# A change to a kernel

A Trainium2 kernel in raw Bass. Each change is traced through the code before it is run; then its result is given, and at the end why.

## The inputs

The reference program's inputs, by name, type and shape:

~~~text
x: float32 [6250, 128]
src: int32 [200000]
dst: int32 [200000]
L0_gnn_w: float32 [256, 128]
L0_gnn_a: float32 [128, 1]
L1_gnn_W: float32 [128, 128]
L1_gnn_A_left: float32 [4, 32, 1]
L1_gnn_A_right: float32 [4, 32, 1]
L1_gnn_residual_projection: float32 [128, 128]
~~~

## The kernel

This version passes the check below. Parts that the changes do not touch are left out, as marked.

~~~python
from contextlib import ExitStack
import concourse.bass as bass
from concourse import mybir
F32 = mybir.dt.float32
BF16 = mybir.dt.bfloat16
I32 = mybir.dt.int32
U32 = mybir.dt.uint32
ALU = mybir.AluOpType
ACT = mybir.ActivationFunctionType
AX = mybir.AxisListType
RMAX = bass.bass_isa.ReduceOp.max
P = 128
C = 128
HEADS = 4
# ... lines 15 to 23 left out
W_T = 36
WIN = P * W_T
STEP = 64
class Stage(ExitStack):
# ... lines 28 to 30 left out
    def semaphore(self, name):
# ... lines 32 to 39 left out
class Chain:
    def __init__(self, eng, sem, per=0):
        self.eng, self.sem, self.per, self.n, self.base, self.it = eng, sem, per, 0, 0, None
    def enter(self, it):
        self.base, self.n, self.it = self.n, 0, it
    def leave(self, iters):
        assert self.n == self.per, (self.n, self.per)
        self.n, self.it, self.base = self.base + self.per * iters, None, 0
    def mark(self, ins):
        self.n += 1
        ins.then_inc(self.sem, 1)
        return self.n
    def wait(self, n):
# ... lines 53 to 63 stand in the diff
GX = 7
R_BYTES = 4 * P
CHUNK = 7
def bin_windows(nc, k, PQ, rows, wide_rows, src_rows, X, src, dst):
    NB, RING, E = NBK, 3, dst.shape[0]
    LANE_G, BLK_G, SUB_B, SUB_T, SPREADS = 8, 7, 7, 6, 4
    HALF, LATE = W_T // 2, 8
    EARLY = W_T - LATE
    SAME, FIRST = 37 * W_T, 2
    F32R = mybir.dt.float32r
    with Stage(nc) as ctx:
        def sb(name, shape, dt=F32):
            return ctx.enter_context(nc.sbuf_tensor(f"bin_{name}", shape, dt))
        def ps(name, shape, dt=F32):
            return ctx.enter_context(nc.psum_tensor(f"bin_{name}", shape, dt))
        s = {n: ctx.semaphore("bin_" + n) for n in (
            "keyed", "chain", "spread", "key_spread", "onehot", "same", "base", "base_summed", "picked", "ranked",
            "rank_summed", "rank_spread", "away", "lanes", "late_lanes", "payload", "slots", "raw", "turned", "bytes", "x_turned",
            "x_in_sbuf", "const", "product", "high", "rest", "low")}
        stored = [ctx.semaphore(f"bin_stored{h}") for h in range(2)]
# ... lines 84 to 89 left out
        away, block_of = sb("away", [P, CHUNK, W_T], I32), sb("block_of", [P, CHUNK, W_T], I32)
# ... lines 91 to 103 left out
        slots_ps = ps("slots", [P, 512])[:, 0:2 * NB]
        turned = ps("turned", [P, 1024], BF16)[0:2 * NB, 0:P]
# ... lines 106 to 110 left out
        with nc.Block() as block:
# ... lines 112 to 138 left out
            def _(dve):
                ch = Chain(dve, s["chain"])
                def place_keys(c, some, arrived, times):
                    at, count = slice(c * CHUNK + some.start, c * CHUNK + some.stop), some.stop - some.start
# ... lines 143 to 145 left out
                    ch.link(nc.vector.tensor_tensor(away[:, some], from_dst, k.thr_i[:, at].unsqueeze(2).to_broadcast([P, count, W_T]),
                                                    ALU.subtract))
                    ch.link(nc.vector.tensor_scalar(from_src, from_src, P - 1, None, ALU.bitwise_and))
                    nc.vector.tensor_scalar(k.slo[:, at], from_src, 1.0, None, ALU.add)
                    nc.vector.tensor_scalar(k.dlo[:, at], away[:, some], 1.0, None, ALU.add)
                    ch.link(nc.vector.tensor_scalar(from_dst, away[:, some], 7, None, ALU.arith_shift_right))
                    nc.vector.scalar_tensor_tensor(out=k.key[:, at], in0=from_dst, scalar=200.0, in1=block_of[:, some], op0=ALU.mult,
# ... lines 153 to 180 left out
                def sum_rank(n):
                    if n >= 2:
                        dve.wait_ge(s["rank_spread"], n - 1)
                        dve.wait_ge(s["away"], n - 1)
                    dve.wait_ge(s["ranked"], n + 1)
                    nc.vector.tensor_reduce(rank_sum[:, n % 2, :], rank_ps, AX.X, ALU.add).then_inc(s["rank_summed"], 1)
                def place(n):
                    if n >= 1:
                        dve.wait_ge(s["slots"], n)
# ... lines 190 to 201 left out
                nc.vector.tensor_scalar(negated[:], k.ident[:], -1.0, None, ALU.mult).then_inc(s["const"], 1)
# ... lines 203 to 220 left out
            def _(pe):
# ... lines 222 to 256 left out
                def fill(n):
# ... lines 258 to 264 left out
                    ins.then_inc(s["slots"], 1)
                def turn(n):
                    pe.wait_ge(s["raw"], n + 1)
                    if n >= 1:
                        pe.wait_ge(s["bytes"], n)
                    nc.tensor.transpose(turned, raw[:, n % 2, :], k.ident_b[:]).then_inc(s["turned"], 1)
# ... lines 271 to 276 left out
                def project(n):
                    pe.wait_ge(s["x_in_sbuf"], n + 1)
                    if n >= 2:
                        pe.wait_ge(s["low"], n - 1)
                    nc.tensor.matmul(prod[:, n % 2, 0:2 * C], xt[:, n % 2, :], k.w0, start=True, stop=False, skip_group_check=True
                                     ).then_inc(s["product"], 1)
                def take_off(n):
                    if n == 0:
                        pe.wait_ge(s["const"], 1)
                    pe.wait_ge(s["high"], n + 1)
                    nc.tensor.matmul(prod[:, n % 2, 0:2 * C], negated[:], PQ[:, n, 0, :], start=False, stop=True, skip_group_check=True
                                     ).then_inc(s["rest"], 1)
                for n in range(-2, NB + 1):
# ... lines 290 to 298 left out
                    if n >= 1:
                        turn(n - 1)
# ... lines 301 to 303 left out
            def _(act):
                def spread_key(n):
                    if n == 0 or n == FIRST:
                        act.wait_ge(s["keyed"], 1 + n // FIRST)
                    elif n % CHUNK == 0:
# ... lines 309 to 311 left out
                    for a in range(3):
                        ins = nc.scalar.copy(wide[:, n % SPREADS, a], k.placed[:, a, n, :].unsqueeze(2).to_broadcast([P, W_T, BLK_G]))
# ... lines 314 to 316 left out
                    nc.scalar.copy(key_b, k.key[:, n, :].unsqueeze(2).to_broadcast([P, W_T, HALF])).then_inc(s["key_spread"], 1)
                def take_base(n):
# ... lines 319 to 321 left out
                    nc.scalar.copy(base_sum[:], base_ps).then_inc(s["base_summed"], 1)
                def measure_ranks(n):
# ... lines 324 to 328 left out
                    ins.then_inc(s["away"], 1)
                def place_late(n):
                    act.wait_ge(s["away"], n + 1)
                    if n >= 1:
                        act.wait_ge(s["slots"], n)
                    nc.scalar.activation(lanes[:, EARLY:W_T], far[:], ACT.Relu, scale=-1.0, bias=k.one_col[:]).then_inc(s["late_lanes"], 1)
                def spread_rank(n):
# ... lines 336 to 338 left out
                    nc.scalar.copy(rank_b[:, 0:EARLY], rank_sum[:, n % 2, 0:EARLY].unsqueeze(2).to_broadcast([P, EARLY, LANE_G])
                                   ).then_inc(s["rank_spread"], 1)
                def take_raw(n):
                    if n >= 2:
                        act.wait_ge(s["turned"], n - 1)
                    act.wait_ge(s["slots"], n + 1)
                    if n == 0:
                        act.wait_ge(s["const"], 1)
                    nc.scalar.activation(k.SL[:, :, n, 0:NB], slots_ps.rearrange("p (a b) -> p a b", a=2), ACT.Identity, bias=minus_one[:])
                    nc.scalar.copy(raw[:, n % 2, :], slots_ps).then_inc(s["raw"], 1)
                def take_bytes(n):
                    act.wait_ge(s["turned"], n + 1)
                    if n >= 2:
                        act.wait_ge(stored[n % 2], 80 * (n // 2))
                    nc.scalar.copy(as_rows[0:2 * NB, n % 2, :], turned)
                    nc.scalar.copy(as_bytes[0:2 * NB, n % 2, :], turned).then_inc(s["bytes"], 1)
                def take_x(n):
# ... lines 356 to 358 left out
                    nc.scalar.copy(xt[:, n % 2, :], xps).then_inc(s["x_in_sbuf"], 1)
                def take_high(n):
                    act.wait_ge(s["product"], n + 1)
                    nc.scalar.copy(PQ[:, n, 0, :], prod[:, n % 2, 0:2 * C]).then_inc(s["high"], 1)
                def take_low(n):
                    act.wait_ge(s["rest"], n + 1)
                    nc.scalar.copy(PQ[:, n, 1, :], prod[:, n % 2, 0:2 * C]).then_inc(s["low"], 1)
                spread_key(0)
                for n in range(-2, NB + 1):
# ... lines 368 to 379 left out
                    if 0 <= n < NB:
                        take_low(n)
# ... lines 382 to 385 left out
                    if 0 <= n + 1 < NB:
                        take_high(n + 1)
def score_edges(nc, k, PQ, rows, e0, den_out, flag, edges):
    NB, PER = NBK, 13
    R = PAIRS * PER
    HOTS, EARLY = 3, 3
    F32R = mybir.dt.float32r
    def of(r):
        pair, step = divmod(r, PER)
        return pair, step, 4 * step, (4 if step < PER - 1 else 1), (2 if pair < PAIRS - 1 else 1)
    def group_of(pair, j):
        return pair * 7 + j
    def steps_of(pair):
        return pair * PER
    with Stage(nc) as ctx:
        def sb(name, shape, dt=F32):
            return ctx.enter_context(nc.sbuf_tensor(f"sc_{name}", shape, dt))
# ... lines 403 to 409 stand in the diff
        away = k.spare_away.rearrange("p (a n l) -> p a n l", n=2, l=P)
        hot = sb("onehot", [P, HOTS, 4, 2, 2, P], F32R)
        zl = sb("leaky", [P, 2, 2, 1024])
        dots = sb("dots", [P, 512])
        ohs = sb("lane_onehot", [P, 2, GX, P], BF16)
        lane_pairs = sb("lane_pairs", [P, 2, 2, NB, 2], BF16)
        ep = k.spare_parts.rearrange("p (h o b q) -> p h o b q", h=2, o=2, q=3)
        rest = sb("rest", [P, 2, NB])
        spread = sb("a_spread", [P, 7 * SCORE_COLS])
        zeros = sb("zeros", [P, 3 * NB], BF16)
        count = sb("lane_count", [P, 2])
        halves = (slice(0, PAIRS), slice(PAIRS, NB))
# ... lines 422 to 426 left out
        def bytes_of(r):
            pair, step, b0, w, nw = of(r)
            at = step % 2 * 4 * R_BYTES
            chunk = got[:, group_of(pair, step // 2) % 2, at:at + w * R_BYTES]
            return chunk.rearrange("p (b a n l) -> p b a n l", a=2, n=2, l=P)
        def late_steps(r):
            pair, step = divmod(r, PER)
            return pair * (PER - 1) + min(step, PER - 1)
        def last_group_step(pair, j):
            return steps_of(pair) + (2 * j + 1 if j < 6 else 12)
# ... lines 437 to 442 stand in the diff
                for pair in range(PAIRS):
                    for j in range(7):
                        g = group_of(pair, j)
                        w = 8 if j < 6 else 1
                        if g >= 2:
                            sp.wait_ge(s["hot"], last_group_step(*divmod(g - 2, 7)) + 1)
                            sp.wait_ge(s["away"], late_steps(last_group_step(*divmod(g - 2, 7)) + 1))
                        to = got[:, g % 2, 0:w * R_BYTES]
                        of_rows = rows[pair, 16 * j:16 * j + 2 * w]
                        if pair == PAIRS - 1:
# ... lines 453 to 459 left out
            def _(dve):
                ch = Chain(dve, s["chain"])
                def make(r):
                    pair, step, b0, w, nw = of(r)
                    g = group_of(pair, step // 2)
                    if r >= HOTS:
                        dve.wait_ge(s["z"], r - HOTS + 1)
                    dve.wait_ge(loaded[g % 2], 16 * (g // 2 + 1))
                    early = min(w, EARLY)
                    nc.vector.tensor_scalar(hot[:, r % HOTS, 0:early, :, 0:nw, :], bytes_of(r)[:, 0:early, :, 0:nw, :],
                                            k.part1[:, 0:1], None, ALU.is_equal).then_inc(s["hot"], 1)
                def leaky(r):
                    pair, step, b0, w, nw = of(r)
                    g = group_of(pair, step // 2)
                    dve.wait_ge(s["positive"], r + 1)
                    z = zps[:, r % 2].rearrange("p (b n l) -> p b n l", n=2, l=P)[:, 0:w, 0:nw, :]
# ... lines 476 to 490 stand in the diff
                    if c >= 2:
                        dve.wait_ge(s["added"], c - 1)
                    if i == 0:
                        dve.wait_ge(s["staged"], pair + 1)
                    compare_lanes(nc, k, ohs[:, c % 2], lane_pairs[:, pair % 2, o, b0:b0 + GX, :]).then_inc(s["lane_hot"], 1)
                nc.vector.memset(zeros[:], 0.0)
                ch.link(nc.vector.memset(spread[:], 0.0))
                nc.vector.tensor_copy(spread[:, 0:6 * (SCORE_COLS + 1) + 1:SCORE_COLS + 1], k.a_col[:].to_broadcast([P, 7]))
                nc.vector.memset(den_out[:, NB:], 1.0).then_inc(s["const"], 1)
                def has_edge(h):
                    rows = halves[h].stop - halves[h].start
                    return ohs[:].rearrange("p h i l -> p (h i l)")[:, 0:rows * NB].rearrange("p (a b) -> p a b", b=NB)
                def find_edges(h):
                    if h >= 1:
                        dve.wait_ge(s["counted"], h)
                    ch.link(nc.vector.tensor_scalar(has_edge(h), k.SLs[:, halves[h], 0:NB], 0.0, None, ALU.is_ge))
                def count_edges(h):
                    nc.vector.tensor_reduce(count[:, h:h + 1], has_edge(h).rearrange("p a b -> p (a b)"), AX.X, ALU.add
                                            ).then_inc(s["counted"], 1)
                def compare_count():
# ... lines 511 to 518 stand in the diff
                        leaky(r - 1)
                    if r in (4, 8):
                        find_edges(r // 4 - 1)
                    if r in (6, 10):
# ... lines 523 to 534 stand in the diff
            def _(pe):
                def gather(r):
                    pair, step, b0, w, nw = of(r)
                    pe.wait_ge(s["hot"], r + 1)
                    if r >= 2:
                        pe.wait_ge(s["leaky"], r - 1)
                    z = zps[:, r % 2].rearrange("p (b n l) -> p b n l", n=2, l=P)
                    for u in range(0, w, 2):
                        v = min(2, w - u)
                        if u + v > EARLY:
                            pe.wait_ge(s["late_hot"], late_steps(r + 1))
                        for b in range(u, u + v):
                            for q in range(2):
                                nc.tensor.matmul(z[:, b, 0:nw, :], PQ[:, b0 + b, q, 0:C], hot[:, r % HOTS, b, 0, 0:nw, :],
                                                 start=(b == u and q == 0), stop=False)
                        for n in range(nw):
                            for q in range(2):
                                ins = nc.tensor.matmul(z[:, u:u + v, n, :], PQ[:, 2 * pair + n, q, C:2 * C], hot[:, r % HOTS, u:u + v, 1, n, :],
                                                       start=False, stop=(n == nw - 1 and q == 1))
                    ins.then_inc(s["z"], 1)
                def dot(pair, j):
                    g = group_of(pair, j)
                    pe.wait_ge(s["leaky"], last_group_step(pair, j) + 1)
                    if j == 0 and pair >= 2:
                        pe.wait_ge(s["kept"], pair - 1)
                    for q in range(4 if j < 6 else 1):
                        zu = zl[:, g % 2, q // 2, q % 2 * 512:(q % 2 + 1) * 512].rearrange("p (b n l) -> p b n l", n=2, l=P)
                        to = dps[32 * q:32 * q + 32, pair % 2, :].rearrange("p (b n l) -> p b n l", n=2, l=P)
                        v, nw = (2 if j < 6 else 1), (2 if pair < PAIRS - 1 else 1)
                        ins = nc.tensor.matmul(to[:, 0:v, 0:nw, :], spread[:, j * SCORE_COLS:(j + 1) * SCORE_COLS], zu[:, 0:v, 0:nw, :],
                                               start=(j == 0), stop=(j == (6 if q == 0 else 5)))
                    ins.then_inc(s["dotted"], 1)
                def turn(pair):
                    pe.wait_ge(s["kept"], pair + 1)
                    if pair >= 1:
                        pe.wait_ge(s["exp"], pair)
                    for c in range(4):
                        ins = nc.tensor.transpose(tps[:, c, :], dots[:, c * P:(c + 1) * P], k.ident[:])
                    ins.then_inc(s["turned"], 1)
                def add(pair, i):
                    c = pair * DEN + i
                    o, b0 = den_items(pair)[i]
                    pe.wait_ge(s["lane_hot"], c + 1)
                    if i == 0:
                        pe.wait_ge(s["parts"], pair + 1)
                    for b in range(GX):
                        at = 3 * (b0 + b)
                        ins = nc.tensor.matmul(nps[:, at:at + 3], ohs[:, c % 2, b, :], ep[:, pair % 2, o, b0 + b, :],
# ... lines 583 to 589 stand in the diff
                        pe.wait_ge(s["counted"], 2)
                        nc.tensor.matmul(cps, k.ones[:], count[:, 0:1], start=True, stop=False)
                        nc.tensor.matmul(cps, k.ones[:], count[:, 1:2], start=False, stop=True).then_inc(s["count_summed"], 1)
                    if r == 18:
                        pe.wait_ge(s["flagged"], 1)
                        nc.tensor.matmul(nps[:, 0:3 * NB], k.ident_b[:], zeros[:], start=True, stop=False).then_inc(s["opened"], 1)
# ... lines 596 to 609 stand in the diff
                def make(r):
                    pair, step, b0, w, nw = of(r)
                    g, c = group_of(pair, step // 2), late_steps(r)
                    act.wait_ge(loaded[g % 2], 16 * (g // 2 + 1))
                    if c >= 1:
                        act.wait_ge(s["late_hot"], c)
                    nc.scalar.activation(away[:, :, 0:nw, :], bytes_of(r)[:, EARLY, :, 0:nw, :], ACT.Abs,
                                         bias=k.part_neg[:, 0:1]).then_inc(s["away"], 1)
                    if r >= HOTS:
                        act.wait_ge(s["z"], r - HOTS + 1)
                    act.wait_ge(s["away"], c + 1)
                    nc.scalar.activation(hot[:, r % HOTS, EARLY, :, 0:nw, :], away[:, :, 0:nw, :], ACT.Relu,
                                         bias=k.one_col[:, 0:1], scale=-1.0).then_inc(s["late_hot"], 1)
                def positive(r):
                    pair, step, b0, w, nw = of(r)
                    g = group_of(pair, step // 2)
                    act.wait_ge(s["z"], r + 1)
                    if step % 2 == 0 and g >= 2:
                        act.wait_ge(s["dotted"], g - 1)
                    z = zps[:, r % 2].rearrange("p (b n l) -> p b n l", n=2, l=P)[:, 0:w, 0:nw, :]
                    y = zl[:, g % 2, step % 2].rearrange("p (b n l) -> p b n l", n=2, l=P)[:, 0:w, 0:nw, :]
                    nc.scalar.activation(y, z, ACT.Relu, scale=1.0 - ALPHA).then_inc(s["positive"], 1)
                def keep(pair):
                    act.wait_ge(s["dotted"], (pair + 1) * 7)
                    if pair >= 1:
                        act.wait_ge(s["turned"], pair)
                    nc.scalar.copy(dots[:], dps[:, pair % 2, :]).then_inc(s["kept"], 1)
                def exponent(pair):
                    act.wait_ge(s["turned"], pair + 1)
                    for o in range(2 if pair < PAIRS - 1 else 1):
                        t = tps[:].rearrange("p (u o) r -> p u o r", o=2)
                        for u in range(2):
                            nc.scalar.activation(
                                e0[:, 2 * pair + o, u:48:2].rearrange("p (j q) -> p j q", q=4),
# ... lines 644 to 649 stand in the diff
                    nw = 2 if pair < PAIRS - 1 else 1
                    nc.scalar.copy(lane_pairs[:, pair % 2, 0:nw], k.SL[:, 0, 2 * pair:2 * pair + nw, 0:NB].unsqueeze(3)
# ... lines 652 to 669 stand in the diff
                                   k.iota_b[:].rearrange("p (u v) -> p u v", v=2).unsqueeze(1).to_broadcast(pairs),
                                   lanes.unsqueeze(2).to_broadcast(pairs), ALU.is_equal)
def layer0_sums(nc, k, parts, xs, den, src_rows, e0, X, S, mean_var):
    NB, PER = NBK, NBK // GX
    R = NB * PER
    RING, LOADS, SPLIT = 3, 4, 4
    BY_SCALAR = (2, 4, 6)
    F32R = mybir.dt.float32r
    with Stage(nc) as ctx:
        def sb(name, shape, dt=F32):
            return ctx.enter_context(nc.sbuf_tensor(f"l0_{name}", shape, dt))
        def ps(name, shape, dt=F32):
            return ctx.enter_context(nc.psum_tensor(f"l0_{name}", shape, dt))
        s = {n: ctx.semaphore("l0_" + n) for n in (
            "chain", "scaled", "scaled_late", "part_high", "part_rest", "part_middle", "part_low",
            "hot", "staged", "lane", "lane_wide", "gathered", "messages", "late_messages", "high", "low", "added", "taken", "summed", "stats")}
# ... lines 686 to 688 left out
        hot = sb("src_onehot", [P, RING, GX, P], BF16)
# ... lines 690 to 703 left out
        with nc.Block() as block:
            @block.sync
            def _(sp):
                for u in range(R):
                    n, g = divmod(u, PER)
                    if u >= LOADS:
                        sp.wait_ge(s["hot"], u - LOADS + 1)
# ... lines 711 to 713 left out
            def _(dve):
                ch = Chain(dve, s["chain"])
# ... lines 716 to 718 left out
                def part_rest(c):
                    wait_scaled(dve, c)
                    dve.wait_ge(s["part_high"], c + 1)
                    nc.vector.tensor_tensor(xs[:, chunk(c), :], xs[:, chunk(c), :], parts[:, chunk(c), 0, :], ALU.subtract
                                            ).then_inc(s["part_rest"], 1)
                def part_low(c):
                    dve.wait_ge(s["part_middle"], c + 1)
                    nc.vector.tensor_tensor(parts[:, chunk(c), 2, :], xs[:, chunk(c), :], parts[:, chunk(c), 1, :], ALU.subtract
                                            ).then_inc(s["part_low"], 1)
                def make(u):
# ... lines 729 to 731 left out
                    nc.vector.tensor_scalar(hot[:, u % RING].rearrange("p i l -> p (i l)"), got[:, u % LOADS], k.part1[:, 0:1],
                                            None, ALU.is_equal).then_inc(s["hot"], 1)
                def weigh(t):
                    n, g = divmod(t, PER)
                    dve.wait_ge(s["gathered"], t + 1)
                    if t >= 2:
                        dve.wait_ge(s["low"], t - 1)
                    nc.vector.tensor_tensor(msg[:, t % 2, 0:SPLIT], gps[:, t % 2, 0:SPLIT * P].rearrange("p (i c) -> p i c", i=SPLIT),
                                            e0[:, n, g * GX:g * GX + SPLIT].unsqueeze(2).to_broadcast([P, SPLIT, C]), ALU.mult
                                            ).then_inc(s["messages"], 1)
                def take_low(t):
                    dve.wait_ge(s["high"], t + 1)
                    nc.vector.tensor_tensor(halves[:, t % 2, :, 1, :], msg[:, t % 2, 0:SPLIT], halves[:, t % 2, :, 0, :], ALU.subtract
                                            ).then_inc(s["low"], 1)
                def take(n):
                    dve.wait_ge(s["added"], (n + 1) * PER)
# ... lines 748 to 755 left out
                def find_lanes(t):
                    n, g = divmod(t, PER)
                    if t >= 2:
                        dve.wait_ge(s["lane_wide"], t - 1)
                    if g == 0:
                        dve.wait_ge(s["staged"], n + 1)
# ... lines 762 to 766 left out
                part_rest(0)
                for t in range(-2, R):
# ... lines 769 to 771 left out
                    if c < PER:
                        part_rest(c)
# ... lines 774 to 781 left out
                    if t >= 0:
                        take_low(t)
# ... lines 784 to 798 left out
            def _(pe):
                def gather(t):
                    n, g = divmod(t, PER)
                    pe.wait_ge(s["hot"], t + 1)
# ... lines 803 to 812 left out
                def add_up(t):
# ... lines 814 to 821 left out
                    pe.wait_ge(s["low"], t + 1)
# ... lines 823 to 827 left out
                    ins.then_inc(s["added"], 1)
# ... lines 829 to 834 left out
            def _(act):
# ... lines 836 to 839 left out
                def part_high(c):
                    wait_scaled(act, c)
                    nc.scalar.copy(parts[:, chunk(c), 0, :], xs[:, chunk(c), :]).then_inc(s["part_high"], 1)
                def part_middle(c):
                    act.wait_ge(s["part_rest"], c + 1)
                    nc.scalar.copy(parts[:, chunk(c), 1, :], xs[:, chunk(c), :]).then_inc(s["part_middle"], 1)
                def widen(t):
                    act.wait_ge(s["lane"], t + 1)
                    if t >= 2:
                        act.wait_ge(s["added"], t - 1)
                    nc.scalar.copy(lane_wide[:, t % 2], lane[:, t % 2]).then_inc(s["lane_wide"], 1)
                def weigh_late(t):
                    n, g = divmod(t, PER)
                    act.wait_ge(s["gathered"], t + 1)
                    if t >= 2:
                        act.wait_ge(s["added"], t - 1)
# ... lines 856 to 860 left out
                def take_high(t):
                    act.wait_ge(s["messages"], t + 1)
                    nc.scalar.copy(halves[:, t % 2, :, 0, :], msg[:, t % 2, 0:SPLIT]).then_inc(s["high"], 1)
                def stage(n):
                    if n >= 2:
                        act.wait_ge(s["lane"], (n - 1) * PER)
                    nc.scalar.copy(lane_pairs[:, n % 2], k.SL[:, 1, n, 0:NB].unsqueeze(2).to_broadcast([P, NB, 2])
                                   ).then_inc(s["staged"], 1)
                stage(0)
                act.wait_ge(s["chain"], 2)
# ... lines 871 to 891 left out
def norm_and_project(nc, k, X, mean_var, hp, R):
    NB, PER = NBK, 3
    HW, W = C + 2 * HEADS, 2 * C + 2 * HEADS
    G = -(-NB // PER)
    with Stage(nc) as ctx:
        def sb(name, shape, dt=F32):
            return ctx.enter_context(nc.sbuf_tensor(f"np_{name}", shape, dt))
        def ps(name, shape):
            return ctx.enter_context(nc.psum_tensor(f"np_{name}", shape, F32))
# ... lines 901 to 903 left out
        xt, rest = sb("turned", [P, 2, PER, C]), sb("rest", [P, 2, PER, HW])
# ... lines 905 to 911 left out
        with nc.Block() as block:
            @block.vector
            def _(dve):
# ... lines 915 to 919 left out
                def take_rest(g):
                    dve.wait_ge(s["high"], g + 1)
                    if g >= 2:
                        dve.wait_ge(s["low"], g - 1)
                    nc.vector.tensor_tensor(rest[:, g % 2, 0:count(g), :], product(g), hp[:, blocks(g), 0, :], ALU.subtract
                                            ).then_inc(s["rest"], 1)
                def take_low(g):
                    dve.wait_ge(s["middle"], g + 1)
                    nc.vector.tensor_tensor(hp[:, blocks(g), 2, :], rest[:, g % 2, 0:count(g), :], hp[:, blocks(g), 1, :],
                                            ALU.subtract).then_inc(s["low"], 1)
# ... lines 930 to 943 left out
            def _(pe):
                def turn(g):
                    pe.wait_ge(s["normed"], g + 1)
                    if g >= 2:
                        pe.wait_ge(s["turned_in_sbuf"], g - 1)
                    for i in range(count(g)):
                        ins = nc.tensor.transpose(tps[:, g % 2, i * C:(i + 1) * C], X[:, g * PER + i, :], k.ident[:])
                    ins.then_inc(s["turned"], 1)
                def multiply(g):
                    pe.wait_ge(s["turned_in_sbuf"], g + 1)
                    if g >= 2:
                        pe.wait_ge(s["rest"], g - 1)
                        pe.wait_ge(s["kept"], g - 1)
# ... lines 957 to 967 left out
            def _(act):
                def take_turned(g):
                    act.wait_ge(s["turned"], g + 1)
# ... lines 971 to 974 left out
                def take_high(g):
                    act.wait_ge(s["product"], g + 1)
                    nc.scalar.copy(hp[:, blocks(g), 0, :], product(g)).then_inc(s["high"], 1)
                def keep(g):
                    nc.scalar.copy(R[:, blocks(g), :], rps[:, g % 2, 0:count(g) * C].rearrange("p (i c) -> p i c", c=C)
                                   ).then_inc(s["kept"], 1)
                def take_middle(g):
                    act.wait_ge(s["rest"], g + 1)
                    nc.scalar.copy(hp[:, blocks(g), 1, :], rest[:, g % 2, 0:count(g), :]).then_inc(s["middle"], 1)
                act.wait_ge(s["chain"], 1)
# ... lines 985 to 992 left out
def layer1(nc, k, hp, wide_rows, spare, X, S, den4):
    NB, PER, AHEAD = NBK, NBK // GX, 9
    R = NB * PER
    RING, LOADS = AHEAD + 2, 3
    CW, HP, FIRST = C + HEADS, 3 * HEADS, 28
    SPLIT, F32R = 3, mybir.dt.float32r
    with Stage(nc) as ctx:
        def sb(name, shape, dt=F32):
            return ctx.enter_context(nc.sbuf_tensor(f"l1_{name}", shape, dt))
        def ps(name, shape, dt=F32):
            return ctx.enter_context(nc.psum_tensor(f"l1_{name}", shape, dt))
# ... lines 1004 to 1008 left out
        hot = sb("onehot", [P, RING + 2, GX, P], BF16)
        src_hot, dst_hot = hot[:, 0:2], hot[:, 2:]
        win, absent = sb("lane_pairs", [P, 2, NB, 2], BF16), sb("absent", [P, NB])
        parts, score, weight = sb("score_parts", [P, NB, HEADS]), sb("score", [P, 2, NB, HEADS]), sb("weight", [P, 2, NB, HEADS])
# ... lines 1013 to 1019 left out
        with nc.Block() as block:
            @block.sync
            def _(sp):
                for u in range(R):
                    b, g = divmod(u, PER)
                    if u >= LOADS:
                        sp.wait_ge(s["hot"], u - LOADS + 1)
# ... lines 1027 to 1030 left out
            def _(dve):
                ch = Chain(dve, s["chain"])
                def make(u):
# ... lines 1034 to 1038 left out
                    at, to = u % 2, 2 + u % RING
                    nc.vector.tensor_scalar(hot[:, at:to + 1:to - at].rearrange("p a i l -> p a (i l)"), got[:, u % LOADS],
                                            k.part1[:, 0:1], None, ALU.is_equal).then_inc(s["hot"], 1)
                def find_top(b):
                    dve.wait_ge(s["staged"], b + 1)
                    dve.wait_ge(s["scored"], (b + 1) * PER)
                    if b >= 2:
                        dve.wait_ge(s["exp"], b - 1)
# ... lines 1047 to 1063 left out
                def weigh(t):
                    b, g = divmod(t, PER)
                    dve.wait_ge(s["gathered"], t + 1)
                    if g == 0:
                        dve.wait_ge(s["exp"], b + 1)
                    if t >= 2:
                        dve.wait_ge(s["added"], t - 1)
# ... lines 1071 to 1076 left out
                def take_low(t):
                    dve.wait_ge(s["high"], t + 1)
                    nc.vector.tensor_tensor(halves[:, t % 2, :, 1, :], msg[:, t % 2, 0:SPLIT, :], halves[:, t % 2, :, 0, :],
                                            ALU.subtract).then_inc(s["low"], 1)
# ... lines 1081 to 1117 left out
            def _(pe):
                def add_scores(u):
# ... lines 1120 to 1123 left out
                    for i in range(GX):
                        n = g * GX + i
                        bank, at = (0, n) if n < FIRST else (1, n - FIRST)
# ... lines 1127 to 1166 left out
            def _(act):
                def stage(b):
                    if b >= 2:
                        act.wait_ge(s["lane"], (b - 1) * PER)
                        act.wait_ge(s["top"], b - 1)
                    nc.scalar.copy(win[:, b % 2], k.SL[:, 0, 0:NB, b].unsqueeze(2).to_broadcast([P, NB, 2])).then_inc(s["staged"], 1)
                def exponent(b):
                    act.wait_ge(s["negated"], b + 1)
                    if b >= 2:
                        act.wait_ge(s["last_message"], (b - 1) * PER)
                        act.wait_ge(s["weights"], (b - 1) * PER)
                    nc.scalar.activation(weight[:, b % 2], score[:, b % 2], ACT.Exp, bias=neg[:, b % 2:b % 2 + 1]
                                         ).then_inc(s["exp"], 1)
# ... lines 1180 to 1189 left out
                def take_high(t):
                    act.wait_ge(s["messages"], t + 1)
                    act.wait_ge(s["weights"], t + 1)
                    nc.scalar.copy(halves[:, t % 2, :, 0, :], msg[:, t % 2, 0:SPLIT, :]).then_inc(s["high"], 1)
# ... lines 1194 to 1223 left out
class General:
    def __init__(self, nc, k, ctx, tag, src, dst):
# ... lines 1226 to 1230 left out
        def sb(name, shape, dt=F32):
            return ctx.enter_context(nc.sbuf_tensor(f"{tag}_{name}", shape, dt))
# ... lines 1233 to 1249 left out
    def prepare(self, nc, k, ctx, src, dst):
        tag = self.tag
        zero = k.S_zero
        ld, zs, ready, io, chain = (ctx.semaphore(f"{tag}_{n}") for n in (
# ... lines 1254 to 1279 left out
def general_project(nc, k, g, name, X, weights, stores):
    width = weights.shape[1]
    tag = f"{g.tag}_{name}"
    with Stage(nc) as ctx:
        def pair(n):
            return [ctx.semaphore(f"{tag}_{n}{h}") for h in range(2)]
        xb, xt = (ctx.enter_context(nc.sbuf_tensor(f"{tag}_{n}", [P, 2, C], F32)) for n in ("block", "turned"))
        stage = ctx.enter_context(nc.sbuf_tensor(f"{tag}_stage", [P, 2, width], F32))
        picked, turned, xt_ok, mul, staged, stored = (pair(n) for n in (
            "picked", "turned_ok", "turned_in_sbuf", "product", "staged", "stored"))
        PER = 16 * len(stores)
# ... lines 1291 to 1328 left out
def general_scores(nc, k, g, tab_a, tab_b, width, combine, steps):
    with Stage(nc) as ctx:
        def pair(n):
            return [ctx.semaphore(f"{g.tag}_score_{n}{h}") for h in range(2)]
        idx_ready, gathered, used = (pair(n) for n in ("indices", "gathered", "used"))
        chain = ctx.semaphore(f"{g.tag}_score_chain")
        PER = 16 * 2 * G
# ... lines 1336 to 1369 left out
def general_denominators(nc, k, g, weight, heads, prepare_weights, den):
    HI, K = k.NI, 4
    L, W = g.T // (2 * K), heads * HI
    with Stage(nc) as ctx:
        def sb(name, shape, dt=F32):
            return ctx.enter_context(nc.sbuf_tensor(f"{g.tag}_den_{name}", shape, dt))
        def sem(name):
            return ctx.semaphore(f"{g.tag}_den_{name}")
# ... lines 1378 to 1380 left out
        ready, chain, opened, closed, zeros = (sem(n) for n in ("weights", "chain", "opened", "closed", "zeros"))
        hot, taken = ([sem(f"{n}{h}") for h in range(2)] for n in ("onehot", "taken"))
# ... lines 1383 to 1432 left out
def general_sums(nc, k, g, table, pick, key, weigh, S, R):
    with Stage(nc) as ctx:
        def sb(name, shape, dt=F32):
            return ctx.enter_context(nc.sbuf_tensor(f"{g.tag}_sum_{name}", shape, dt))
        def sem(name):
            return ctx.semaphore(f"{g.tag}_sum_{name}")
# ... lines 1439 to 1444 left out
        chain = sem("chain")
        PER, STEPS = 16 * G, 7
# ... lines 1447 to 1546 left out
        first, others, added = sem("first_loaded"), sem("others_loaded"), sem("added")
# ... lines 1548 to 1598 left out
def general_layer1(nc, k, src, dst, X, S, R, den4):
    with Stage(nc) as ctx:
# ... lines 1601 to 1607 left out
        HW = C + 2 * HEADS
# ... lines 1609 to 1643 left out
    nc.br_eq(value, expected, on_true=f"{label}_first", on_false=f"{label}_second", engines=ENGINES)
# ... lines 1645 to 1742 left out
    NB = k.NI
# ... lines 1744 to 1753 left out
def add_and_norm(nc, k, tag, X, S):
    NB = k.NI
    with Stage(nc) as ctx:
        stat = ctx.enter_context(nc.sbuf_tensor(f"{tag}_stat", [P, NB], F32))
        ask = ctx.enter_context(nc.sbuf_tensor(f"{tag}_ask", [P, 1], F32))
        chain, a_req, a_done = (ctx.semaphore(f"{tag}_{n}") for n in (
# ... lines 1760 to 1790 left out
def elu_and_norm(nc, k, X, S, R, den4, eps, out):
    NB, PER, BANKS, N = NBK, 4, 8, out.shape[0]
# ... lines 1793 to 1795 left out
    with Stage(nc) as ctx:
        def sb(name, shape, dt=F32):
            return ctx.enter_context(nc.sbuf_tensor(f"fin_{name}", shape, dt))
# ... lines 1799 to 1820 left out
        with nc.Block() as block:
# ... lines 1822 to 1859 left out
                    nc.vector.tensor_tensor(apart[:, b], stats[:, b, 1], stats[:, b, 4], ALU.subtract).then_inc(s["chain"], 1)
# ... lines 1861 to 1937 left out
            def _(act):
# ... lines 1939 to 1941 left out
                def positive(g):
# ... lines 1943 to 1948 left out
                def exponent(g):
                    if g >= BANKS:
                        act.wait_ge(s["negative"], g + 1)
                    nc.scalar.activation(flat(R, g), flat(R, g), ACT.Exp, scale=-1.0).then_inc(s["exponent"], 1)
# ... lines 1953 to 1975 left out
def gnn_program(nc, x, src, dst, w0, a0, w1, a_left, a_right, w_res, out):
# ... lines 1977 to 1981 left out
    with Stage(nc) as ctx:
        def sb(name, shape, dt=F32):
            return ctx.enter_context(nc.sbuf_tensor(name, shape, dt))
# ... lines 1985 to 2001 left out
        e0 = sb("e0", [P, k.NI, k.NI])
# ... lines 2003 to 2020 left out
        S, R, den4 = sb("S", [P, k.NI, C]), sb("R", [P, k.NI, C]), sb("den4", [P, k.NI, HEADS])
# ... lines 2022 to 2056 left out
~~~

## The check

Each version is built for the chip and then run in the instruction-level simulator with its race detector on. The run must end, and the outputs must be finite and agree with the reference within bounds. A version can fail by a data race, a semaphore race, a deadlock, NaN or inf, wrong values, a read of memory that it has not written, or a refusal by the build. The simulator fills memory that was never written with NaN and refuses most reads of bytes that still belong to an earlier tile.

## Change 1, to the kernel above

~~~diff
--- before.py
+++ after.py
@@ -53,11 +53,6 @@
         self.eng.wait_ge(self.sem, n if self.it is None else self.it * self.per + (self.base + n))
     def link(self, ins):
         self.wait(self.mark(ins))
-def split3(nc, chain, value, hi, mid, lo, rest):
-    chain.link(nc.vector.tensor_copy(hi, value))
-    chain.link(nc.vector.tensor_tensor(rest, value, hi, ALU.subtract))
-    chain.link(nc.vector.tensor_copy(mid, rest))
-    return nc.vector.tensor_tensor(lo, rest, mid, ALU.subtract)
 NBK = 49
 PAIRS = 25
 SCORE_COLS = 32
@@ -403,7 +398,7 @@
         def ps(name, shape, dt=F32):
             return ctx.enter_context(nc.psum_tensor(f"sc_{name}", shape, dt))
         s = {n: ctx.semaphore("sc_" + n) for n in (
-            "const", "chain", "hot", "away", "late_hot", "z", "positive", "leaky", "dotted", "kept", "turned", "exp", "parts", "staged", "lane_hot", "added", "opened",
+            "const", "chain", "hot", "away", "late_hot", "z", "positive", "leaky", "dotted", "kept", "turned", "exp", "part_high", "part_rest", "part_middle", "parts", "staged", "lane_hot", "added", "opened",
             "closed", "counted", "count_summed", "flagged")}
         loaded = [ctx.semaphore(f"sc_loaded{h}") for h in range(2)]
         got = k.spare_bytes[:, 0:2 * 8 * R_BYTES].rearrange("p (g c) -> p g c", g=2)
@@ -437,6 +432,23 @@
         def den_items(pair):
             return [(o, 7 * g) for o in range(2 if pair < PAIRS - 1 else 1) for g in range(7)]
         DEN = 14
+        def slots(pair):
+            first = (pair + 1) * PER
+            if pair == PAIRS - 2:
+                at = dict(keep=3, turn=4, exponent=5, stage=5, high=6, rest=6, middle=7, low=7)
+                items = [8 + i // 2 for i in range(DEN)]
+            elif pair == PAIRS - 1:
+                at = dict(keep=2, turn=2, exponent=2, stage=1, high=2, rest=2, middle=2, low=2)
+                items = [2 + i // 2 for i in range(DEN)]
+            else:
+                at = dict(keep=3, turn=4, exponent=6, stage=7, high=7, rest=8, middle=9, low=10)
+                items = [11, 12, 12] + list(range(13, 24))
+            return {n: first + a for n, a in at.items()}, [first + a for a in items]
+        def due(name, r):
+            return [pair for pair in range(PAIRS) if slots(pair)[0][name] == r]
+        def items_due(r):
+            return [(pair, i) for pair in range(PAIRS) for i in range(len(den_items(pair))) if slots(pair)[1][i] == r]
+        LAST = slots(PAIRS - 1)[1][-1] + 1
         with nc.Block() as block:
             @block.sync
             def _(sp):
@@ -476,15 +488,19 @@
                     y = zl[:, g % 2, step % 2].rearrange("p (b n l) -> p b n l", n=2, l=P)[:, 0:w, 0:nw, :]
                     nc.vector.scalar_tensor_tensor(out=y, in0=z, scalar=ALPHA, in1=y, op0=ALU.mult, op1=ALU.add
                                                    ).then_inc(s["leaky"], 1)
-                def split(pair):
-                    n0 = 2 * pair
-                    if pair >= 2:
-                        dve.wait_ge(s["added"], (pair - 1) * DEN)
-                    dve.wait_ge(s["exp"], pair + 1)
+                def take_rest(pair):
+                    n0, nw = 2 * pair, (2 if pair < PAIRS - 1 else 1)
+                    dve.wait_ge(s["part_high"], pair + 1)
+                    if pair >= 1:
+                        dve.wait_ge(s["part_middle"], pair)
+                        dve.wait_ge(s["parts"], pair)
+                    nc.vector.tensor_tensor(rest[:, 0:nw], e0[:, n0:n0 + nw, 0:NB], ep[:, pair % 2, 0:nw, :, 0], ALU.subtract
+                                            ).then_inc(s["part_rest"], 1)
+                def take_low(pair):
                     nw = 2 if pair < PAIRS - 1 else 1
-                    e = ep[:, pair % 2, 0:nw]
-                    split3(nc, ch, e0[:, n0:n0 + nw, 0:NB], e[:, :, :, 0], e[:, :, :, 1], e[:, :, :, 2], rest[:, 0:nw]
-                           ).then_inc(s["parts"], 1)
+                    dve.wait_ge(s["part_middle"], pair + 1)
+                    nc.vector.tensor_tensor(ep[:, pair % 2, 0:nw, :, 2], rest[:, 0:nw], ep[:, pair % 2, 0:nw, :, 1], ALU.subtract
+                                            ).then_inc(s["parts"], 1)
                 def lane_hot(pair, i):
                     c = pair * DEN + i
                     o, b0 = den_items(pair)[i]
@@ -511,8 +527,7 @@
                     dve.wait_ge(s["count_summed"], 1)
                     nc.vector.tensor_scalar(flag[:], cps, float(edges), None, ALU.is_equal).then_inc(s["flagged"], 1)
                 make(0)
-                for r in range(R + 2 * PER):
-                    pair, step = divmod(r, PER)
+                for r in range(LAST):
                     if r + 1 < R:
                         make(r + 1)
                     if 1 <= r <= R:
@@ -523,12 +538,16 @@
                         count_edges(r // 4 - 1)
                     if r == 14:
                         compare_count()
-                    if step == 10 and 1 <= pair <= PAIRS:
-                        split(pair - 1)
-                    if 2 <= pair:
-                        for i in ((step,) if step < PER - 1 else (step, step + 1)):
-                            if i < len(den_items(pair - 2)):
-                                lane_hot(pair - 2, i)
+                    if r == slots(PAIRS - 1)[1][0]:
+                        lane_hot(PAIRS - 1, 0)
+                        lane_hot(PAIRS - 1, 1)
+                    for pair in due("rest", r):
+                        take_rest(pair)
+                    for pair in due("low", r):
+                        take_low(pair)
+                    for pair, i in items_due(r):
+                        if pair < PAIRS - 1 or i >= 2:
+                            lane_hot(pair, i)
                 dve.wait_ge(s["closed"], 1)
                 nc.vector.tensor_reduce(den_out[:, 0:NB], nps[:, 0:3 * NB].rearrange("p (i q) -> p i q", q=3), AX.X, ALU.add)
             @block.tensor
@@ -583,7 +602,7 @@
                                                start=False, stop=False, skip_group_check=True)
                     ins.then_inc(s["added"], 1)
                 pe.wait_ge(s["const"], 1)
-                for r in range(R + 2 * PER + 1):
+                for r in range(LAST + 1):
                     if r < R:
                         gather(r)
                     if r == 12:
@@ -596,14 +615,10 @@
                     pair, step = divmod(r - 2, PER)
                     if 2 <= r < R + 2 and (step % 2 == 1 or step == PER - 1):
                         dot(pair, step // 2)
-                    pair, step = divmod(r - 1, PER)
-                    if pair >= 2:
-                        for i in ((step,) if step < PER - 1 else (step, step + 1)):
-                            if i < len(den_items(pair - 2)):
-                                add(pair - 2, i)
-                    pair, step = divmod(r, PER)
-                    if step == 6 and 1 <= pair <= PAIRS:
-                        turn(pair - 1)
+                    for pair, i in items_due(r - 1):
+                        add(pair, i)
+                    for pair in due("turn", r):
+                        turn(pair)
                 nc.tensor.matmul(nps[:, 0:3 * NB], k.ident_b[:], zeros[:], start=False, stop=True).then_inc(s["closed"], 1)
             @block.scalar
             def _(act):
@@ -644,6 +659,16 @@
                                 t[:, u, o, :].rearrange("p (q j) -> p j q", j=SCORE_COLS)[:, 0:6, :], ACT.Exp)
                         ins = nc.scalar.activation(e0[:, 2 * pair + o, 48:49], t[:, 0, o, 6:7], ACT.Exp)
                     ins.then_inc(s["exp"], 1)
+                def take_high(pair):
+                    n0, nw = 2 * pair, (2 if pair < PAIRS - 1 else 1)
+                    act.wait_ge(s["exp"], pair + 1)
+                    if pair >= 2:
+                        act.wait_ge(s["added"], (pair - 1) * DEN)
+                    nc.scalar.copy(ep[:, pair % 2, 0:nw, :, 0], e0[:, n0:n0 + nw, 0:NB]).then_inc(s["part_high"], 1)
+                def take_middle(pair):
+                    nw = 2 if pair < PAIRS - 1 else 1
+                    act.wait_ge(s["part_rest"], pair + 1)
+                    nc.scalar.copy(ep[:, pair % 2, 0:nw, :, 1], rest[:, 0:nw]).then_inc(s["part_middle"], 1)
                 def stage(pair):
                     if pair >= 2:
                         act.wait_ge(s["lane_hot"], (pair - 1) * DEN)
@@ -652,18 +677,21 @@
                                    .to_broadcast([P, nw, NB, 2])).then_inc(s["staged"], 1)
                 act.wait_ge(s["const"], 1)
                 make(0)
-                for r in range(R + PER):
+                for r in range(LAST):
                     if r + 1 < R and of(r + 1)[3] > EARLY:
                         make(r + 1)
                     if 1 <= r <= R:
                         positive(r - 1)
-                    pair, step = divmod(r, PER)
-                    if step == 5 and pair >= 1:
-                        keep(pair - 1)
-                    if step == 8 and pair >= 1:
-                        exponent(pair - 1)
-                    if step == 11 and pair >= 1:
-                        stage(pair - 1)
+                    for pair in due("keep", r):
+                        keep(pair)
+                    for pair in due("exponent", r):
+                        exponent(pair)
+                    for pair in due("stage", r):
+                        stage(pair)
+                    for pair in due("high", r):
+                        take_high(pair)
+                    for pair in due("middle", r):
+                        take_middle(pair)
 def compare_lanes(nc, k, out, lanes):
     pairs = [P, GX, P // 2, 2]
     return nc.vector.tensor_tensor(out.rearrange("p i (u v) -> p i u v", v=2),
~~~

### Trace

1. The diff, hunk by hunk.
 - `split3` is deleted.
 - Semaphores `part_high`, `part_rest`, `part_middle` are added.
 - `slots`, `due`, `items_due`, `LAST` form a new schedule table.
 - `split` becomes `take_rest` and `take_low` on DVE (`ep`, `rest`, `e0`; increments of `part_rest`, `parts`).
 - The DVE loop runs to `LAST`; rest, low and `lane_hot` come from the table, with items 0 and 1 of the last pair pulled forward.
 - PE issues `add` from `items_due(r - 1)` and `turn` from `due`; it runs to `LAST + 1`.
 - ACT gains `take_high` and `take_middle` (`ep` planes 0 and 1); its loop uses `due`.

2. Table values, with PER=13, PAIRS=25, R=325.
 - Pair 0: first=13; keep 16, turn 17, exponent 19, stage 20, high 20, rest 21, middle 22, low 23. Items 24, 25, 25, 26..36: 3+11=14 entries.
 - Pair 22: first=299; items 310, 311, 311, 312..322, so i=11, 12, 13 sit at 320, 321, 322.
 - Pair 23 (`PAIRS - 2`): first=312; keep 315, turn 316, exponent 317, high and rest 318, middle and low 319. Items 8+i//2: 320, 320, 321, 321, ... 326, 326.
 - Pair 24: first=325; stage 326, the others 327. Items 327, 327, ..., of which seven are used, ending at 330. `LAST` = 333+1 = 334.
 - Pairs 22 and 23 share rounds 320 to 322. This is followed in step 7.

3. Does any use of `split3` or its links remain? The only printed call was in `split`, which goes too. `Chain.n` counts marks as they are emitted, so the remaining `ch.link` calls stay consistent with fewer increments. Callers in left-out lines, if any, cannot be seen.

4. Are the new split operands ordered? `take_high` waits `exp >= pair+1`, so `e0` has landed, and `added >= (pair-1)*DEN` frees the `ep` half that pair-2 used. For pair 2 that is 14, exactly pair 0's adds. `take_rest` waits `part_high >= pair+1`. Its write of `rest` follows `part_middle >= pair` (ACT's last read) and `parts >= pair` (DVE's last read). `take_middle` waits `part_rest >= pair+1`. `take_low` reads `rest`, written on the same engine. The Trainium skill's VectorE page says the DRAIN after every DVE op does not make such a read safe, but `part_middle >= pair+1` is incremented only after ACT saw `part_rest`, so that wait covers it. `add` with i=0 waits `parts >= pair+1`, which transitively covers all three planes. All operands are SBUF, on DVE and ACT: legal.

5. Does the earlier start clash with the counting in `ohs`? `find_edges` runs at 4 and 8, `count_edges` at 6 and 10, and `compare_count` at 14 waits `count_summed`, which follows both counts. The first `lane_hot` is at round 24. PE opens `nps` with zeros at r=18; the first `add` is at PE round 25. No overlap there.

6. Does a middle trip progress? For pair p, c=14p+2 is issued at DVE round first+12 and waits `added >= 14p+1`, the add of item 0, issued at PE round first+12. For p=0 that is round 25. PE's `gather(25)` needs `hot >= 26` from `make(25)` (DVE round 24), `leaky >= 24` from `leaky(23)` (DVE round 24), and `late_hot` from ACT's `make(25)` in its round 24. Its dot needs `leaky` at most 24. So PE reaches `add(0,0)`, and DVE proceeds. Item 3 at round 26 waits `added >= 2`, met by `add(0,1)` in PE round 26. The last item of p is at first+23 and pair p+1 starts at first+24, so c rises by one each time. `stage(p)` needs `lane_hot >= 14(p-1)`, which pair p-2 completed ten rounds earlier. The `keep` at first+3 needs the seventh dot, at PE round first+1. Ordinary pairs run.

7. What order do the items take in the shared rounds? `items_due(r)` iterates `for pair in range(PAIRS) for i in ...`. At 320 it yields (22,11), (23,0), (23,1); at 321, (22,12), (23,2), (23,3); at 322, (22,13), (23,4), (23,5). The slot numbers are
 - (22,11): c=22*14+11=319;
 - (23,0): c=322;
 - (23,1): c=323;
 - (22,12): c=320.
 The numbering jumps over 320 and 321, yet the semaphores count issues.

8. Does a wait feel the jump? `lane_hot` begins `c = pair * DEN + i` and then `if c >= 2: dve.wait_ge(s["added"], c - 1)`. Up to and including (22,11), DVE has issued 22*14+12 = 320 lane compares. (22,11) itself waits `added >= 318`, which is reachable. (23,0) then waits `added >= 321`.

9. Can `added` reach 321? Each `add` gives one `ins.then_inc(s["added"], 1)`. PE's emitted order is the same list: after 320 adds, the last being (22,11) in PE round 321, comes `add(23,0)`, whose line `pe.wait_ge(s["lane_hot"], c + 1)` asks for 323. `lane_hot` stands at 320, since DVE has not passed its own wait. `added` stands at 320. DVE needs 321 from PE, and PE needs 323 from DVE; both queues are in order, and no other printed increment of either semaphore exists. This is a cycle with fixed counts on every schedule.

10. Could left-out lines alter this? The whole of `add`, with its `ins.then_inc`, and the whole of `lane_hot` is printed. Only the sync engine's tail for the last pair is unseen, and it touches `loaded`.

11. The remaining places. Pair 23 ends at 326 and pair 24 begins at 327, so no mixing there. The pulled-forward items (24,0) and (24,1) are excluded later by `i >= 2`, so each is issued once. At 326, `stage(24)` wants `lane_hot >= 322`, which is sound in itself but is never reached after the stall. ACT then stops too.

12. Weighing. The new split chain is ordered by its waits, and no race or unwritten read was found before round 320. The certain fault is the interleaving of pairs 22 and 23 in rounds 320 to 322 against waits computed from `pair * DEN + i`. The forecast is a stall: DVE waiting for `added` 321 with PE waiting for `lane_hot` 323, both at 320.

Verdict before the run: it deadlocks (chance of passing: 3 in 100).

### Result

The version deadlocked.

~~~text
DeadlockException: Deadlock detected!
simulate(): machine quiescent with 5 timeline(s) still parked — deadlock:
  Core 0: PE waits for DVE, DVE waits for PE.
  The program has branches, so an instruction said to be still to come may never run.
  Core 0: PE is stuck at I-21429 (EventSemaphore, just before kernel.py:601): sc_lane_hot (Sem118) is 320 and must be >= 323. DVE I-11998 (TensorTensor, kernel.py:697) would add 1, but comes 1 instruction after I-11997, where DVE is stuck; 22 more instructions would add to it.
  Core 0: DVE is stuck at I-11997 (EventSemaphore, just before kernel.py:697): sc_added (Sem119) is 320 and must be >= 321. PE I-21436 (Matmult, kernel.py:601) would add 1, but comes 7 instructions after I-21429, where PE is stuck; 22 more instructions would add to it.
  Core 0: PL is stuck at I-24721 (EventSemaphore, just before kernel.py:37): barrier_Pool_Activation_PE_DVE_SP_gather (Sem96) is 1 and must be >= 4. ACT I-24712 (Drain, just after kernel.py:671) would add 1, but comes 15 instructions after I-24687, where ACT is stuck; 166 more instructions would add to it.
  Core 0: SP is stuck at I-24719 (EventSemaphore, just before kernel.py:2046): barrier_Pool_Activation_PE_DVE_SP_release (Sem97) is 0 and must be >= 1. PL I-24722 (EventSemaphore, just before kernel.py:37) would add 4, but comes 1 instruction after I-24721, where PL is stuck; 41 more instructions would add to it.
  ... the rest is left out
~~~

## Trying a fix

Steps 7 to 9 found this fault: PE holds `sc_lane_hot` at 320 awaiting 323, while DVE holds `sc_added` at 320 awaiting 321, because `items_due` puts (23,0) before (22,12). A repair must finish pair 22 by round 320; moving pair 23 later would run it into pair 24.

~~~diff
--- before.py
+++ after.py
@@ -443,5 +443,5 @@
             else:
                 at = dict(keep=3, turn=4, exponent=6, stage=7, high=7, rest=8, middle=9, low=10)
-                items = [11, 12, 12] + list(range(13, 24))
+                items = [11, 12, 12] + [min(a, 21) if pair == PAIRS - 3 else a for a in range(13, 24)]
             return {n: first + a for n, a in at.items()}, [first + a for a in items]
         def due(name, r):
~~~

Round 320 now yields (22,11), (22,12), (22,13), (23,0), (23,1), so `c` rises by one throughout. DVE's third item there waits for PE round 321, whose `gather(321)` needs only `make(321)` and `leaky(319)`, both issued before the lane compares, and ACT's round 320. Pair 24 starts after pair 23 ends. The remaining risk is a fault in the final rounds, which the stall hid; their waits trace through to `LAST`. Chance of passing: 91 in 100.

The patched version passed the check.

The passing run confirms the order of pairs 22 to 24; the patched version was not run on a chip. The patch cures the fault and keeps the split chain. Round 320 takes five compares, the last three waiting for adds of PE's round 321. "A repair must finish pair 22 by round 320; moving pair 23 later would run it into pair 24" is false: pair 23's 14 items fit into rounds 322 to 326 at no more than three a round, after (22,13) and before pair 24, and `c` would again rise by one throughout (not run). Sorting each round's items by `c` would not help, because the items of round 320 are already in that order and (22,12) is due only in round 321.

## Why change 1 failed

The rule comes from the code: the semaphores count issues, so a wait computed from an item's `c` counts the intended items only where `c` equals the number of items issued before it. The old loops guarded it by giving each pair's items their own 13 rounds. The Trainium skill's hang page lists unsatisfiable semaphore waits as a cause of kernel hangs, so a chip would hang too (not run).

The trace in hindsight. The forecast was right, by the true cause. Steps 7 to 9 decided it.

Step 6 is false in "`late_hot` from ACT's `make(25)` in its round 24": r = 25 is step 12 with w = 1, so ACT's guard skips `make(25)`, and `gather(25)` has no `late_hot` wait. Its "So PE reaches" argument also speaks of "its dot", but PE round 25 gives divmod(23, 13) = (1, 10), which issues none. The conclusion survives.

Step 10 is false in "Only the sync engine's tail for the last pair is unseen": a few lines before `bytes_of` are left out too.

The result settles that those hidden lines did not prevent the stall. The patched version's pass supports the new split chain.

To carry over. When a schedule table replaces nested loops and waits are computed from an item's number, list the issue order wherever adjacent groups' round ranges meet, especially at special-cased last groups. Check that each item's number equals the count of items already issued.
